# A change to a kernel

A Trainium2 kernel in raw Bass. Each change is traced through the code before it is run; then its result is given, and at the end why.

## The kernel

This version passes the check below. Parts that the changes do not touch are left out, as marked.

~~~python
import math
import numpy as np
import concourse.bass as bass
from concourse import mybir
from contextlib import ExitStack
F32 = mybir.dt.float32
BF16 = mybir.dt.bfloat16
ALU = mybir.AluOpType
ACT = mybir.ActivationFunctionType
AX = mybir.AxisListType
NB, T, D = 8, 256, 128
NT = T // 128
H0 = 8
NLEAF, LW, DEPTH = 256, 16, 8
NCH = NLEAF * LW // 128
DI, NS, DTR, KC = 256, 16, 64, 4
# ... lines 17 to 20 left out
BIG = 1e30
LN_EPS = 1e-5
class Count:
    def __init__(self, sem, per, credit=0):
        self.sem, self.per, self.credit = sem, per, credit
    def at(self, it, k, lag=0):
        return it * self.per + (k + self.credit - lag)
# ... lines 28 to 30 left out
        self.filled = [ctx.enter_context(nc.semaphore(f"filled{b}")) for b in range(8)]
        self.drained = [ctx.enter_context(nc.semaphore(f"drained{b}")) for b in range(8)]
# ... lines 33 to 35 left out
        self.banks, self.iterations, self.at = banks, iterations, {}
# ... lines 37 to 42 left out
    def out(self, name):
        return self.banks.ps[:, self.at[name][0], :]
    def free(self, it, name):
        b, _, before = self.at[name]
        return self.banks.drained[b], it * self.nd[b] + (self.banks.base_drained[b] + before + 1)
    def filled(self, it, name):
        b, n, _ = self.at[name]
        return self.banks.filled[b], it * self.nf[b] + (self.banks.base_filled[b] + n)
    def sem_filled(self, name):
        return self.banks.filled[self.at[name][0]]
    def sem_drained(self, name):
        return self.banks.drained[self.at[name][0]]
# ... lines 55 to 58 left out
class Core:
    def __init__(self, nc, ctx, dram):
        self.nc, self.ctx, self.dram = nc, ctx, dram
        self.banks = Banks(nc, ctx)
        self.xT = self.sb(ctx, "xT", [128, NB * T])
        self.mod = [self.sb(ctx, f"mod{i}", [128, 6, NB]) for i in range(2)]
        self.mean_w = self.sb(ctx, "mean_w", [128, 128])
        self.ident = self.sb(ctx, "ident", [128, 128])
# ... lines 67 to 69 left out
    def sb(self, ctx, name, shape, dt=F32):
        return ctx.enter_context(self.nc.sbuf_tensor(name, shape, dt))
    def sem(self, name):
        return self.ctx.enter_context(self.nc.semaphore(name))
EPS_LN, EPS_RMS, EPS_TINY, EPS_HALFLOG, EPS_ONE = range(5)
EPS_VALUES = (LN_EPS, 1e-6, 1e-5, 0.5 * math.log(2.0 ** 16), 1.0)
class Norm:
    def __init__(self, core, jobs, name, cent, sq, rs, centered, squared, scaled):
        self.c, self.jobs, self.name = core, jobs, name
        self.cent, self.sq, self.rs = cent, sq, rs
        self.centered, self.squared, self.scaled = centered, squared, scaled
    def pe_mean(self, pe, it, src):
        pe.wait_ge(*self.jobs.free(it, self.name + "mean"))
        self.c.nc.tensor.matmul(self.jobs.out(self.name + "mean")[:, 0:T], self.c.mean_w[:, :], src,
                                               start=True, stop=True).then_inc(self.jobs.sem_filled(self.name + "mean"), 1)
    def pe_var(self, pe, it, k):
        pe.wait_ge(self.squared.sem, self.squared.at(it, k))
        self.pe_var_ready(pe, it)
    def pe_var_ready(self, pe, it):
        pe.wait_ge(*self.jobs.free(it, self.name + "var"))
        self.c.nc.tensor.matmul(self.jobs.out(self.name + "var")[:, 0:T], self.c.mean_w[:, :],
                                               self.sq[:, :], start=True, stop=True).then_inc(self.jobs.sem_filled(self.name + "var"), 1)
    def dve_center(self, dve, it, src):
        dve.wait_ge(*self.jobs.filled(it, self.name + "mean"))
        self.c.nc.vector.tensor_tensor(self.cent[:, :], src,
                                                         self.jobs.out(self.name + "mean")[:, 0:T],
                                                         ALU.subtract).then_inc(self.jobs.sem_drained(self.name + "mean"), 1)
        dve.drain()
        dve.sem_inc(self.centered.sem, 1)
    def act_square(self, act, it, k=1):
        act.wait_ge(self.centered.sem, self.centered.at(it, k))
        self.c.nc.scalar.activation(self.sq[:, :], self.cent[:, :], ACT.Square).then_inc(self.squared.sem, 1)
    def act_root(self, act, it, k, sample=False):
        self.act_square(act, it, k)
        self.act_rsqrt(act, it, sample)
    def act_rsqrt(self, act, it, sample=False):
# ... lines 106 to 118 left out
        last = nc.scalar.activation(self.rs[:, :], self.rs[:, :], ACT.Exp, scale=-0.5)
        last.then_inc(self.jobs.sem_drained(self.name + "var"), 1)
        act.drain()
        act.sem_inc(self.scaled.sem, 1)
def cols(b):
    return bass.ds(b * T, T)
def spread(ap, n, at=1):
# ... lines 126 to 128 left out
def prepare(core):
    nc, d = core.nc, core.dram
    with ExitStack() as ctx:
        sb = lambda *a: core.sb(ctx, *a)
        c = sb("c", [128, 2, NB])
        s = sb("s", [128, 2, NB])
        wmod = sb("wmod", [128, 2, 6 * D])
        sign = sb("sign", [128, 2, NB])
        loads, ready, silu, have_one = (core.sem(n) for n in ("prep_loads", "prep_consts", "prep_silu", "prep_mod"))
        jobs = Jobs(core.banks, [("mod0", 0, 1), ("mod1", 1, 1)], 1)
        with nc.Block() as block:
            @block.sync
            def _(sp):
                for i in range(2):
                    sp.dma_start(c[:, i, :], d[f"c{i}"]).then_inc(loads, 16)
# ... lines 144 to 149 stand in the diff
                for b in range(8):
                    pool.sem_inc(core.banks.drained[b], 1)
                pool.sem_inc(core.one, 1)
                nc.gpsimd.memset(core.mean_w[:, :], 1.0 / D)
# ... lines 154 to 158 left out
            def _(act):
                act.wait_ge(loads, 96)
                nc.scalar.activation(s[:, :, :], c[:, :, :], ACT.Silu).then_inc(silu, 1)
            @block.tensor
            def _(pe):
                pe.wait_ge(silu, 1)
                for i in range(2):
                    pe.wait_ge(*jobs.free(0, f"mod{i}"))
# ... lines 167 to 169 left out
                    last.then_inc(jobs.sem_filled(f"mod{i}"), 1)
            @block.vector
            def _(dve):
                for i in range(2):
                    m = core.mod[i]
                    dve.wait_ge(*jobs.filled(0, f"mod{i}"))
                    nc.vector.tensor_copy(m[:, :, :].rearrange("p a b -> p (a b)"),
                                                       jobs.out(f"mod{i}")[:, 0:6 * NB]).then_inc(jobs.sem_drained(f"mod{i}"), 1)
# ... lines 178 to 191 left out
def attention0(core):
    nc, d = core.nc, core.dram
    with ExitStack() as ctx:
        sb = lambda *a: core.sb(ctx, *a)
# ... lines 196 to 200 left out
        cent, lsq, lrs = sb("cent0", [128, T]), sb("lsq0", [128, T]), sb("lrs0", [128, T])
        V = sb("V0", [128, NT, H0 * D])
        sq, a, bq, c, rq, qk = (sb(n + "0", [128, 2, 2 * T]) for n in ("sq", "a", "bq", "cq", "rq", "qkn"))
        P = sb("P0", [128, 2, 384])
        rd = sb("rd0", [128, 2, T])
        oT = sb("oT0", [128, H0, T])
        loads = core.sem("l0a_loads")
        S = lambda n, per, credit=0: Count(core.sem("l0a_" + n), per, credit)
        centered, squared, scaled, h_ready = S("centered", 1), S("squared", 1), S("scaled", 1), S("h_ready", 1)
        V_ready, sq_ready, ab_ready, c_ready = S("V_ready", 4), S("sq_ready", H0), S("ab_ready", H0), S("c_ready", H0)
        rq_ready, qkn_ready = S("rq_ready", H0), S("qkn_ready", H0, 2)
        P_ready, P_masked = S("P_ready", H0, 2), S("P_masked", H0)
        rd_ready, o_ready = S("rd_ready", H0), S("o_ready", H0, 2)
        plan = [("mean", 6, 1), ("var", 7, 1)] + [(f"V{j}", j % 4, 1) for j in range(4)]
# ... lines 215 to 224 left out
        jobs = Jobs(core.banks, plan, NB)
        norm = Norm(core, jobs, "", cent, lsq, lrs, centered, squared, scaled)
        x = core.xT
        with nc.Block() as block:
# ... lines 229 to 356 left out
            def _(dve):
# ... lines 358 to 360 left out
                with dve.Fori(0, NB) as b:
# ... lines 362 to 398 left out
                    nc.vector.scalar_tensor_tensor(x[:, cols(b)], jobs.out("WO")[:, 0:T],
                                                                core.mod[0][:, 2, bass.ds(b, 1)], x[:, cols(b)],
                                                                ALU.mult, ALU.add).then_inc(jobs.sem_drained("WO"), 1)
# ... lines 402 to 404 left out
class Routed:
    def __init__(self, core, ctx, nets):
        sb = lambda *a: core.sb(ctx, *a)
# ... lines 408 to 413 left out
        self.b2 = [sb(f"b2_{n}", [128, 2 * D]) for n in nets]
        self.loads = core.sem(f"loads_{nets}")
        self.total = 16 * 6 * len(nets)
    def load(self, core, sp):
        for i, n in enumerate(self.nets):
            for part in ("nw", "nb", "w1", "b1", "w2", "b2"):
                dst = {"nw": self.nw, "nb": self.nb, "w1": self.w1, "b1": self.b1, "w2": self.w2, "b2": self.b2}[part][i]
                sp.dma_start(dst[:, :], core.dram[f"{n}_{part}"]).then_inc(self.loads, 16)
def routed0(core):
    nc, R = core.nc, core.routed
    G = 3 * NT
    NP = NCH // 2
    net_of = lambda i: R if i < 3 else F
# ... lines 427 to 468 stand in the diff
                F.load(core, sp)
            @block.tensor
            def _(pe):
                pe.wait_ge(R.loads, R.total)
                pe.wait_ge(consts.sem, 1)
                pe.sem_inc(hid_used.sem, hid_used.credit)
                def route(b, i, src):
                    pe.wait_ge(*jobs.free(b, f"R{i}"))
                    for t in range(NT):
                        o = jobs.out(f"R{i}")[:, t * NLEAF:(t + 1) * NLEAF]
# ... lines 479 to 495 stand in the diff
                        if p < NP:
                            n = f"H{i}.{p}"
                            pe.wait_ge(*jobs.free(b, n))
                            for c in (2 * p, 2 * p + 1):
# ... lines 500 to 578 stand in the diff
                                                        jobs.out(n)[:, (c % 2) * T:(c % 2 + 1) * T], func,
                                                        bias=net_of(i).b1[i % 3][:, c:c + 1])
# ... lines 581 to 621 stand in the diff
                nc.gpsimd.memset(rows1[:, :], 1.0)
                pool.drain()
                nc.gpsimd.affine_select(out=expand[:, :], in_=expand[:, :], compare_op=ALU.is_ge, fill=0.0, base=0,
# ... lines 625 to 627 left out
                                        pattern=[[-1, 16 * 128]], channel_multiplier=LW)
                pool.drain()
                pool.sem_inc(consts.sem, 1)
# ... lines 631 to 642 stand in the diff
                    nc.vector.tensor_copy(two(pa, 1)[:, :, :, 1], bits[:, 0:g, 0:1])
                    nc.vector.tensor_scalar(two(pa, 1)[:, :, :, 0], bits[:, 0:g, 0:1], -1.0, 1.0, ALU.mult, ALU.add)
                    dve.drain()
                    for lv in range(1, DEPTH):
                        n = 2 ** lv
                        src, dst = path[(lv + 1) % 2][:, 0:g, 0:n], two(path[lv % 2], n)
                        nc.vector.tensor_tensor(dst[:, :, :, 1], src, bits[:, 0:g, n - 1:2 * n - 1], ALU.mult)
# ... lines 650 to 665 stand in the diff
                                                           jobs.out(n)[:, (c % 2) * T:(c % 2 + 1) * T],
                                                           net_of(i).b1[i % 3][:, c:c + 1], 0.0, ALU.add, ALU.max)
# ... lines 668 to 717 stand in the diff
    NG = NS // 2
    with ExitStack() as ctx:
        sb = lambda *a: core.sb(ctx, *a)
        win, wx, wdt, wout = sb("win", [128, 2 * DI]), sb("wx", [128, 2, 96]), sb("wdt", [64, DI]), sb("wout", [128, 2, D])
        cw, cb, bdt = sb("convw", [128, 2, KC]), sb("convb", [128, 2]), sb("bdt", [128, 2])
        A, Dp = sb("A", [128, 2, NS]), sb("Dp", [128, 2])
        sel = sb("sel", [96, 2 * NS * 128])
        h = sb("h2", [128, T])
        cent, lsq, lrs = sb("cent2", [128, T]), sb("lsq2", [128, T]), sb("lrs2", [128, T])
# ... lines 727 to 730 left out
        loads = core.sem("l1a_loads")
        S = lambda n, per, credit=0: Count(core.sem("l1a_" + n), per, credit)
        centered, squared, scaled, h_ready = S("centered", 1), S("squared", 1), S("scaled", 1), S("h_ready", 1)
# ... lines 734 to 738 left out
        plan = [("mean", 6, 1), ("var", 7, 1), ("X0", 6, 1), ("X1", 7, 1), ("XD", 6, 1), ("DT", 7, 1), ("Y0", 0, 1), ("Y1", 1, 1)]
# ... lines 740 to 742 left out
        jobs = Jobs(core.banks, plan, NB)
        norm = Norm(core, jobs, "", cent, lsq, lrs, centered, squared, scaled)
        x = core.xT
        flat = lambda ap: ap.rearrange("p a b -> p (a b)")
        with nc.Block() as block:
            @block.sync
            def _(sp):
# ... lines 750 to 755 left out
            def _(pool):
# ... lines 757 to 761 left out
            def _(pe):
# ... lines 763 to 933 left out
        sb = lambda *a: core.sb(ctx, *a)
# ... lines 935 to 945 left out
        cent, lsq, lrs = sb("cent3", [128, T]), sb("lsq3", [128, T]), sb("lrs3", [128, T])
# ... lines 947 to 949 left out
        V = sb("V3", [128, NT, H1 * E1])
# ... lines 951 to 956 left out
        mx, sm = sb("mx3", [128, NT, H1]), sb("sm3", [128, NT, H1])
        oT = sb("oT3", [128, H1 // 2, T])
        gl, hid = sb("gl3", [128, FC, T]), sb("hid3", [128, FC, T])
        loads, consts = core.sem("l1f_loads"), core.sem("l1f_consts")
        S = lambda n, per, credit=0: Count(core.sem("l1f_" + n), per, credit)
# ... lines 962 to 1003 left out
        FRONT, MID, LATE = range(3)
        w_loaded = core.sem("l1f_weights")
        front_ok, values_ok, mid_ok, late_ok = (core.sem(f"l1f_{n}_weights") for n in ("front", "values", "mid", "late"))
        pe_steps = core.sem("l1f_pe_steps")
        qk_used, wv_used, wo_used, w1_used, w2_used = (core.sem(f"l1f_{n}_used") for n in ("wqk", "wv", "wo", "w1", "w2"))
        xs_ready, xv_ready, xs2_ready, V_ready = S("xs", 1), S("xv", 1), S("xs2", 1), S("V", NT)
        sq_ready, ab_ready, c_ready, ss_ready, rn_ready = S("sq", 2 * NT), S("ab", 2 * NT), S("c", 2 * NT, 2), S("ss", 2 * NT), S("rn", 2 * NT)
        qn_ready, t_ready = S("qn", 2 * NT, 2), S("turned", 2 * NT, 2 * NT)
        z_ready, e_ready, rs_ready, p_ready, band_ready = (S(n, NT) for n in ("z", "exps", "sums", "p", "band"))
        o_ready, pc_ready, band2_ready = S("o", NT), S("pc", NT), S("band2", NT, 1)
        centered, squared, scaled, xn_ready = S("centered", 1), S("squared", 1), S("scaled", 1), S("xn", 1)
# ... lines 1015 to 1018 left out
        order = (two(MID, "S0", 5, 4) + [(LATE, "mean", 6)] + Z(0, (0, 1, 2, 7)) + [(LATE, "var", 6)] + Tn(MID, 1, (3, 5, 4, 6))
                 + two(MID, "S1", 3, 5) + two(MID, "V0", 4, 6) + two(MID, "V1", 0, 1)
                 + [(LATE, "F0", 2), (LATE, "F1", 7), (LATE, "F2", 4)] + Z(1, (0, 1, 6, 3)) + Tn(FRONT, 0, (5, 2, 7, 4))
                 + two(MID, "O0", 5, 2) + [(LATE, "OUT2", 4)] + two(MID, "O1", 7, 0) + [(MID, "WO", 1)])
        jobs = Jobs(core.banks, [(n, b, 1) for _, n, b in order], N + 2)
        norm = Norm(core, jobs, "", cent, lsq, lrs, centered, squared, scaled)
        heads_view = lambda ap: ap.rearrange("p (h e) -> p h e", e=EH)
        def every_iteration(eng, body):
            body(0, True, False, False)
            body(1, True, True, False)
            with eng.Fori(2, N) as it:
                body(it, True, True, True)
            body(N, False, True, True)
            body(N + 1, False, False, True)
# ... lines 1033 to 1062 left out
                def skip(part, it):
                    pe.drain()
                    for _, n, b in [o for o in order if o[1] in part]:
                        pe.sem_inc(core.banks.filled[b], 1)
                        pe.sem_inc(core.banks.drained[b], 1)
# ... lines 1068 to 1072 left out
                def turn(it, t, step):
                    for y in range(2):
                        pe.wait_ge(qn_ready.sem, qn_ready.at(step, 2 * t + y + 1))
                        for j in range(2):
                            n = f"T{t}.{y}.{j}"
                            pe.wait_ge(*jobs.free(it, n))
                            for i in range(4):
                                src = qn[:, t, y, 8 * j + 2 * i:8 * j + 2 * i + 2, :, :].rearrange("p h s e -> p (h s e)")
                                last = nc.tensor.transpose(jobs.out(n)[:, i * 128:(i + 1) * 128], src, core.ident[:, :])
                            last.then_inc(jobs.sem_filled(n), 1)
# ... lines 1083 to 1318 left out
                def body(it, front, mid, late):
                    m = it - 1
                    if front:
                        rotary_sum(it, 0, 0)
                        unit(it, 0, 0)
                    if mid:
                        by_sum(m, 0)
                    if front:
                        rotary_sum(it, 0, 1)
                        unit(it, 0, 1)
                    if mid:
                        by_sum(m, 1)
                    if front:
                        rotary_sum(it, 1, 0)
                        unit(it, 1, 0)
                        rotary_sum(it, 1, 1)
                        unit(it, 1, 1)
# ... lines 1336 to 1482 left out
        core = Core(nc, ctx, dram)
# ... lines 1484 to 1543 left out
    pairs = np.arange(0, E1, 2, dtype=f)
# ... lines 1545 to 1547 left out
    scale = np.tile((((pairs + f(0.4 * E1)) / f(1.4 * E1))[None, :] ** ((t - T // 2) / f(W // 2))[:, None]).astype(f), 2)
# ... lines 1549 to 1569 left out
~~~

## The check

Each version is built for the chip and then run in the instruction-level simulator with its race detector on. The run must end, and the outputs must be finite and agree with the reference within bounds. A version can fail by a data race, a semaphore race, a deadlock, NaN or inf, wrong values, a read of memory that it has not written, or a refusal by the build. The simulator fills memory that was never written with NaN and refuses most reads of bytes that still belong to an earlier tile.

## Change 1, to the kernel above

~~~diff
--- before.py
+++ after.py
@@ -144,6 +144,7 @@
                     sp.dma_start(wmod[:, i, :], d[f"wmod{i}"]).then_inc(loads, 16)
                 sp.dma_start(core.xT[:, :], d["xT"]).then_inc(loads, 16)
                 sp.dma_start(core.ident[:, :], d["ident"]).then_inc(loads, 16)
+                core.routed.load(core, sp)
                 sp.wait_ge(loads, 96)
             @block.gpsimd
             def _(pool):
@@ -427,42 +428,47 @@
     with ExitStack() as ctx:
         sb = lambda *a: core.sb(ctx, *a)
         F = Routed(core, ctx, "f")
-        h, xn, yT = (sb(n, [128, T]) for n in ("h1", "xn1", "yT1"))
+        h, xn, yT, yf = (sb(n, [128, T]) for n in ("h1", "xn1", "yT1", "yf1"))
         cent, lsq, lrs = sb("cent1", [128, T]), sb("lsq1", [128, T]), sb("lrs1", [128, T])
         rows1 = sb("rows1", [1, 128])
         expand = sb("expand", [128, 16 * 128], BF16)
         bits, pa, pb = (sb(n, [128, G, NLEAF]) for n in ("bits", "path_a", "path_b"))
-        ohT = sb("ohT", [128, 3, 2 * T])
-        mask = sb("leafmask", [128, 3, 2 * T], BF16)
+        pb3 = sb("path_b3", [128, NT, NLEAF])
+        ohT = sb("ohT", [128, 4, 2 * T])
+        mask = sb("leafmask", [128, 4, 2 * T], BF16)
         hid = sb("hid", [128, 4, 2 * T])
         qkv = sb("qkv1", [128, 3, T])
-        V = sb("V1", [128, T])
-        P, PT = sb("P1", [128, NT, T]), sb("PT1", [128, NT, T])
+        P = sb("P1", [128, NT, T])
         mx, sm, rsm = (sb(n, [128, NT]) for n in ("mx1", "sm1", "rsm1"))
         S = lambda n, per, credit=0: Count(core.sem("l0f_" + n), per, credit)
         centered, squared, scaled = S("centered", 2), S("squared", 2), S("scaled", 2)
-        h_ready, xn_ready, oh_ready, mask_ready, oht_ready = S("h_ready", 1), S("xn_ready", 1), S("onehot", 2), S("mask", 4), S("ohT", 4)
+        h_ready, xn_ready, oh_ready, oh3_ready = (S(n, 1) for n in ("h_ready", "xn_ready", "onehot", "onehot3"))
+        mask_ready, oht_ready, mask3_ready, oht3_ready = S("mask", 3), S("ohT", 3), S("mask3", 1), S("ohT3", 1)
         hid_act, hid_dve, hid_used = S("hid_act", 4 * NP // 2), S("hid_dve", 4 * NP // 2), S("hid_used", 4 * NP, 4)
-        qkv_ready, V_ready, mx_ready, e_ready, P_ready, PT_ready, y_ready = (
-            S("qkv", 3), S("V", 1), S("max", 1), S("exps", 1), S("P", 1), S("PT", 1), S("y", 1))
+        qkv_ready, V_ready, mx_ready, e_ready, P_ready, PT_ready, y_ready, yf_ready = (
+            S("qkv", 3), S("V", 1), S("max", 1), S("exps", 1), S("P", 1), S("PT", 1), S("y", 1), S("yf", 1))
         consts = S("consts", 1)
-        plan = [("mean", 6, 1), ("var", 7, 1), ("xmean", 6, 1), ("xvar", 7, 1)]
-        plan += [(f"R{i}", 6 + i % 2, 1) for i in range(3)] + [(f"T{i}", 6 + (i + 1) % 2, 1) for i in range(3)]
-        ring = 0
-        def net_plan(i):
-            nonlocal ring
-            out = [(f"A{i}", 4 + i % 2, 1)]
+        FRONT, MID, LATE = range(3)
+        order, ring = [], 0
+        for i in range(4):
+            order.append((LATE if i == 3 else MID, f"A{i}", 4 + i % 2))
             for p in range(NP):
-                out.append((f"H{i}.{p}", ring % 4, 1))
+                order.append((LATE if i == 3 else MID, f"H{i}.{p}", ring % 4))
                 ring += 1
-            return out
-        for i in range(3):
-            plan += net_plan(i)
-        plan += [("Vt", 6, 1), ("S", 7, 1), ("PT", 6, 1), ("AV", 7, 1), ("R3", 6, 1), ("T3", 7, 1)] + net_plan(3)
-        jobs = Jobs(core.banks, plan, NB)
+        order += [(MID, "Vt", 6), (MID, "S", 7), (FRONT, "mean", 6), (FRONT, "var", 6), (FRONT, "xmean", 7), (MID, "PT", 6),
+                  (FRONT, "xvar", 7), (MID, "AV", 6), (MID, "R3", 7), (FRONT, "R0", 6), (FRONT, "R1", 7), (FRONT, "R2", 6),
+                  (MID, "T3", 7), (FRONT, "T0", 6), (FRONT, "T1", 7), (FRONT, "T2", 6)]
+        jobs = Jobs(core.banks, [(n, b, 1) for _, n, b in order], NB + 2)
         args = (cent, lsq, lrs, centered, squared, scaled)
         norm, xnorm = Norm(core, jobs, "", *args), Norm(core, jobs, "x", *args)
         x = core.xT
+        def every_iteration(eng, body):
+            body(0, True, False, False)
+            body(1, True, True, False)
+            with eng.Fori(2, NB) as it:
+                body(it, True, True, True)
+            body(NB, False, True, True)
+            body(NB + 1, False, False, True)
         with nc.Block() as block:
             @block.sync
             def _(sp):
@@ -479,17 +485,14 @@
                         nc.tensor.matmul(o, src[:, t * 128:(t + 1) * 128], net_of(i).nw[i % 3][:, :], start=True, stop=False)
                         last = nc.tensor.matmul(o, rows1[:, :], net_of(i).nb[i % 3][:, :], start=False, stop=True)
                     last.then_inc(jobs.sem_filled(f"R{i}"), 1)
-                def turn(b, i, g):
+                def turn(b, i, path, g):
                     pe.wait_ge(*jobs.free(b, f"T{i}"))
                     for lt in range(2):
                         for t in range(NT):
                             last = nc.tensor.transpose(jobs.out(f"T{i}")[:, lt * T + t * 128:lt * T + (t + 1) * 128],
-                                                       pb[:, g + t, lt * 128:(lt + 1) * 128], core.ident[:, :])
+                                                       path[:, g + t, lt * 128:(lt + 1) * 128], core.ident[:, :])
                     last.then_inc(jobs.sem_filled(f"T{i}"), 1)
-                def net(b, i, src):
-                    k = i % 3
-                    pe.wait_ge(mask_ready.sem, mask_ready.at(b, i + 1))
-                    pe.wait_ge(oht_ready.sem, oht_ready.at(b, i + 1))
+                def net(b, i, src, between):
                     acc = jobs.out(f"A{i}")[:, 0:T]
                     pe.wait_ge(*jobs.free(b, f"A{i}"))
                     for p in range(NP + 1):
@@ -500,79 +503,115 @@
                                 o = jobs.out(n)[:, (c % 2) * T:(c % 2 + 1) * T]
                                 lt = c // 16
                                 nc.tensor.matmul(o, expand[:, (c % 16) * 128:(c % 16 + 1) * 128],
-                                                 mask[:, k, lt * T:(lt + 1) * T], start=True, stop=False)
+                                                 mask[:, i, lt * T:(lt + 1) * T], start=True, stop=False)
                                 last = nc.tensor.matmul(o, net_of(i).w1[i % 3][:, c * 128:(c + 1) * 128], src[:, :],
                                                         start=False, stop=True)
                             last.then_inc(jobs.sem_filled(n), 1)
                         if p == 0:
                             for lt in range(2):
-                                nc.tensor.matmul(acc, net_of(i).b2[i % 3][:, lt * D:(lt + 1) * D], ohT[:, k, lt * T:(lt + 1) * T],
+                                nc.tensor.matmul(acc, net_of(i).b2[i % 3][:, lt * D:(lt + 1) * D], ohT[:, i, lt * T:(lt + 1) * T],
                                                  start=(lt == 0), stop=False)
                         else:
                             m = p - 1
                             made = hid_act if m % 2 == 0 else hid_dve
-                            pe.wait_ge(made.sem, made.at(b, i * (NP // 2) + m // 2 + 1))
+                            pe.wait_ge(made.sem, made.at(b - 1, i * (NP // 2) + m // 2 + 1))
                             for c in (2 * m, 2 * m + 1):
                                 last = nc.tensor.matmul(acc, net_of(i).w2[i % 3][:, c * D:(c + 1) * D],
                                                         hid[:, m % 4, (c % 2) * T:(c % 2 + 1) * T],
                                                         start=False, stop=(c == NCH - 1))
                             if m < NP - 1:
                                 last.then_inc(hid_used.sem, 1)
+                        between(p)
                     last.then_inc(jobs.sem_filled(f"A{i}"), 1)
                     pe.sem_inc(hid_used.sem, 1)
-                with pe.Fori(0, NB) as b:
-                    norm.pe_mean(pe, b, x[:, cols(b)])
-                    norm.pe_var(pe, b, 1)
-                    pe.wait_ge(h_ready.sem, h_ready.at(b, 1))
-                    xnorm.pe_mean(pe, b, h[:, :])
-                    xnorm.pe_var(pe, b, 2)
-                    pe.wait_ge(xn_ready.sem, xn_ready.at(b, 1))
-                    for i in range(3):
-                        route(b, i, xn)
-                    pe.wait_ge(oh_ready.sem, oh_ready.at(b, 1))
-                    for i in range(3):
-                        turn(b, i, i * NT)
-                    for i in range(3):
-                        net(b, i, xn)
-                    pe.wait_ge(qkv_ready.sem, qkv_ready.at(b, 3))
-                    pe.wait_ge(*jobs.free(b, "Vt"))
-                    for t in range(NT):
-                        last = nc.tensor.transpose(jobs.out("Vt")[:, t * 128:(t + 1) * 128],
-                                                   qkv[:, 2, t * 128:(t + 1) * 128], core.ident[:, :])
-                    last.then_inc(jobs.sem_filled("Vt"), 1)
-                    pe.wait_ge(*jobs.free(b, "S"))
-                    for t in range(NT):
-                        last = nc.tensor.matmul(jobs.out("S")[:, t * T:(t + 1) * T], qkv[:, 0, t * 128:(t + 1) * 128],
-                                                qkv[:, 1, :], start=True, stop=True)
-                    last.then_inc(jobs.sem_filled("S"), 1)
-                    pe.wait_ge(P_ready.sem, P_ready.at(b, 1))
-                    pe.wait_ge(*jobs.free(b, "PT"))
-                    for kt in range(NT):
+                def small(it, front, mid, p):
+                    m = it - 1
+                    if mid and p == 1:
+                        pe.wait_ge(qkv_ready.sem, qkv_ready.at(m, 3))
+                        pe.wait_ge(*jobs.free(it, "Vt"))
                         for t in range(NT):
-                            last = nc.tensor.transpose(jobs.out("PT")[:, kt * T + t * 128:kt * T + (t + 1) * 128],
-                                                       P[:, t, kt * 128:(kt + 1) * 128], core.ident[:, :])
-                    last.then_inc(jobs.sem_filled("PT"), 1)
-                    pe.wait_ge(PT_ready.sem, PT_ready.at(b, 1))
-                    pe.wait_ge(V_ready.sem, V_ready.at(b, 1))
-                    pe.wait_ge(*jobs.free(b, "AV"))
-                    for kt in range(NT):
-                        last = nc.tensor.matmul(jobs.out("AV")[:, 0:T], V[:, kt * 128:(kt + 1) * 128], PT[:, kt, :],
-                                                start=(kt == 0), stop=(kt == NT - 1))
-                    last.then_inc(jobs.sem_filled("AV"), 1)
-                    pe.wait_ge(y_ready.sem, y_ready.at(b, 1))
-                    pe.wait_ge(F.loads, F.total)
-                    route(b, 3, yT)
-                    pe.wait_ge(oh_ready.sem, oh_ready.at(b, 2))
-                    turn(b, 3, 0)
-                    net(b, 3, yT)
+                            last = nc.tensor.transpose(jobs.out("Vt")[:, t * 128:(t + 1) * 128],
+                                                       qkv[:, 2, t * 128:(t + 1) * 128], core.ident[:, :])
+                        last.then_inc(jobs.sem_filled("Vt"), 1)
+                        pe.wait_ge(*jobs.free(it, "S"))
+                        for t in range(NT):
+                            last = nc.tensor.matmul(jobs.out("S")[:, t * T:(t + 1) * T], qkv[:, 0, t * 128:(t + 1) * 128],
+                                                    qkv[:, 1, :], start=True, stop=True)
+                        last.then_inc(jobs.sem_filled("S"), 1)
+                    if front and p == 2:
+                        norm.pe_mean(pe, it, x[:, bass.ds(it * T, T)])
+                    if front and p == 3:
+                        pe.wait_ge(squared.sem, squared.at(it, 1))
+                        norm.pe_var_ready(pe, it)
+                    if front and p == 6:
+                        pe.wait_ge(h_ready.sem, h_ready.at(it, 1))
+                        xnorm.pe_mean(pe, it, h[:, :])
+                    if mid and p == 7:
+                        pe.wait_ge(P_ready.sem, P_ready.at(m, 1))
+                        pe.wait_ge(*jobs.free(it, "PT"))
+                        for kt in range(NT):
+                            for t in range(NT):
+                                last = nc.tensor.transpose(jobs.out("PT")[:, kt * T + t * 128:kt * T + (t + 1) * 128],
+                                                           P[:, t, kt * 128:(kt + 1) * 128], core.ident[:, :])
+                        last.then_inc(jobs.sem_filled("PT"), 1)
+                    if front and p == 8:
+                        pe.wait_ge(squared.sem, squared.at(it, 2))
+                        xnorm.pe_var_ready(pe, it)
+                    if mid and p == 9:
+                        pe.wait_ge(PT_ready.sem, PT_ready.at(m, 1))
+                        pe.wait_ge(V_ready.sem, V_ready.at(m, 1))
+                        pe.wait_ge(*jobs.free(it, "AV"))
+                        for kt in range(NT):
+                            last = nc.tensor.matmul(jobs.out("AV")[:, 0:T], qkv[:, 2, kt * 128:(kt + 1) * 128], P[:, kt, :],
+                                                    start=(kt == 0), stop=(kt == NT - 1))
+                        last.then_inc(jobs.sem_filled("AV"), 1)
+                    if mid and p == 11:
+                        pe.wait_ge(y_ready.sem, y_ready.at(m, 1))
+                        pe.wait_ge(F.loads, F.total)
+                        route(it, 3, yT)
+                    if front and p == 12:
+                        pe.wait_ge(xn_ready.sem, xn_ready.at(it, 1))
+                        for i in range(3):
+                            route(it, i, xn)
+                    if p == NP:
+                        if mid:
+                            pe.wait_ge(oh3_ready.sem, oh3_ready.at(m, 1))
+                            turn(it, 3, pb3, 0)
+                        if front:
+                            pe.wait_ge(oh_ready.sem, oh_ready.at(it, 1))
+                            for i in range(3):
+                                turn(it, i, pb, i * NT)
+                def body(it, front, mid, late):
+                    if mid:
+                        for i in range(3):
+                            pe.wait_ge(mask_ready.sem, mask_ready.at(it - 1, i + 1))
+                            pe.wait_ge(oht_ready.sem, oht_ready.at(it - 1, i + 1))
+                            net(it, i, xn, lambda p: None)
+                    if late:
+                        pe.wait_ge(mask3_ready.sem, mask3_ready.at(it - 2, 1))
+                        pe.wait_ge(oht3_ready.sem, oht3_ready.at(it - 2, 1))
+                        pe.wait_ge(yf_ready.sem, yf_ready.at(it - 2, 1))
+                        net(it, 3, yf, lambda p: small(it, front, mid, p))
+                    else:
+                        for p in range(NP + 1):
+                            small(it, front, mid, p)
+                    if not (front and mid and late):
+                        pe.drain()
+                        for part, _, b in order:
+                            if not (front, mid, late)[part]:
+                                pe.sem_inc(core.banks.filled[b], 1)
+                                pe.sem_inc(core.banks.drained[b], 1)
+                        if mid and not late:
+                            pe.sem_inc(hid_used.sem, NP)
+                every_iteration(pe, body)
             @block.scalar
             def _(act):
                 act.wait_ge(R.loads, R.total)
                 act.preload_act_table_set("natural_log_exp_and_others")
-                def hidden(b, i, func, pairs):
+                def hidden(b, i, func, pairs, between=None):
                     for p in pairs:
                         n = f"H{i}.{p}"
-                        act.wait_ge(hid_used.sem, hid_used.at(b, i * NP + p + 1, 4))
+                        act.wait_ge(hid_used.sem, hid_used.at(b - 1, i * NP + p + 1, 4))
                         act.wait_ge(*jobs.filled(b, n))
                         for c in (2 * p, 2 * p + 1):
                             last = nc.scalar.activation(hid[:, p % 4, (c % 2) * T:(c % 2 + 1) * T],
@@ -581,41 +620,73 @@
                         last.then_inc(jobs.sem_drained(n), 1)
                         act.drain()
                         act.sem_inc((hid_act if p % 2 == 0 else hid_dve).sem, 1)
-                with act.Fori(0, NB) as b:
-                    norm.act_root(act, b, 1)
-                    xnorm.act_root(act, b, 2, sample=True)
-                    for i in range(3):
-                        act.wait_ge(*jobs.filled(b, f"T{i}"))
-                        nc.scalar.activation(mask[:, i, :], jobs.out(f"T{i}"), ACT.Copy, scale=BIG, bias=-BIG).then_inc(jobs.sem_drained(f"T{i}"), 1)
+                        if between is not None:
+                            between(p)
+                def small(it, front, mid, p):
+                    m = it - 1
+                    if mid and p == 1:
+                        act.wait_ge(*jobs.filled(it, "Vt"))
+                        nc.scalar.activation(qkv[:, 2, :], jobs.out("Vt")[:, 0:T], ACT.Copy).then_inc(jobs.sem_drained("Vt"), 1)
                         act.drain()
-                        act.sem_inc(mask_ready.sem, 1)
-                    for i in range(3):
-                        hidden(b, i, ACT.Relu, range(0, NP, 2))
-                        act.wait_ge(*jobs.filled(b, f"A{i}"))
-                        nc.scalar.activation(qkv[:, i, :], jobs.out(f"A{i}")[:, 0:T], ACT.Copy).then_inc(jobs.sem_drained(f"A{i}"), 1)
+                        act.sem_inc(V_ready.sem, 1)
+                    if front and p == 2:
+                        norm.act_square(act, it, 1)
+                    if p == 3:
+                        act.preload_act_table_set("natural_log_exp_and_others")
+                    if mid and p == 3:
+                        act.wait_ge(mx_ready.sem, mx_ready.at(m, 1))
+                        for t in range(NT):
+                            last = nc.scalar.activation(P[:, t, :], jobs.out("S")[:, t * T:(t + 1) * T], ACT.Exp,
+                                                        scale=1.0 / math.sqrt(D), bias=mx[:, t:t + 1], accum_out=sm[:, t:t + 1])
+                        last.then_inc(jobs.sem_drained("S"), 1)
                         act.drain()
-                        act.sem_inc(qkv_ready.sem, 1)
-                    act.wait_ge(*jobs.filled(b, "Vt"))
-                    nc.scalar.activation(V[:, :], jobs.out("Vt")[:, 0:T], ACT.Copy).then_inc(jobs.sem_drained("Vt"), 1)
-                    act.drain()
-                    act.sem_inc(V_ready.sem, 1)
-                    act.wait_ge(mx_ready.sem, mx_ready.at(b, 1))
-                    for t in range(NT):
-                        last = nc.scalar.activation(P[:, t, :], jobs.out("S")[:, t * T:(t + 1) * T], ACT.Exp,
-                                                    scale=1.0 / math.sqrt(D), bias=mx[:, t:t + 1], accum_out=sm[:, t:t + 1])
-                    last.then_inc(jobs.sem_drained("S"), 1)
-                    act.drain()
-                    act.sem_inc(e_ready.sem, 1)
-                    act.wait_ge(*jobs.filled(b, "PT"))
-                    nc.scalar.activation(PT[:, :, :].rearrange("p a b -> p (a b)"), jobs.out("PT"), ACT.Copy).then_inc(jobs.sem_drained("PT"), 1)
-                    act.drain()
-                    act.sem_inc(PT_ready.sem, 1)
-                    act.wait_ge(*jobs.filled(b, "T3"))
-                    nc.scalar.activation(mask[:, 0, :], jobs.out("T3"), ACT.Copy, scale=BIG, bias=-BIG).then_inc(jobs.sem_drained("T3"), 1)
-                    act.drain()
-                    act.sem_inc(mask_ready.sem, 1)
-                    act.wait_ge(F.loads, F.total)
-                    hidden(b, 3, ACT.Gelu, range(NP))
+                        act.sem_inc(e_ready.sem, 1)
+                    if front and p == 3:
+                        norm.act_rsqrt(act, it)
+                    if front and p == 7:
+                        xnorm.act_square(act, it, 2)
+                    if mid and p == 7:
+                        act.wait_ge(*jobs.filled(it, "PT"))
+                        nc.scalar.activation(P[:, :, :].rearrange("p a b -> p (a b)"), jobs.out("PT"), ACT.Copy)\
+                            .then_inc(jobs.sem_drained("PT"), 1)
+                        act.drain()
+                        act.sem_inc(PT_ready.sem, 1)
+                    if front and p == 8:
+                        act.preload_act_table_set("natural_log_exp_and_others")
+                        xnorm.act_rsqrt(act, it, sample=True)
+                    if p == NP - 1:
+                        if mid:
+                            act.wait_ge(*jobs.filled(it, "T3"))
+                            nc.scalar.activation(mask[:, 3, :], jobs.out("T3"), ACT.Copy, scale=BIG, bias=-BIG)\
+                                .then_inc(jobs.sem_drained("T3"), 1)
+                            act.drain()
+                            act.sem_inc(mask3_ready.sem, 1)
+                        if front:
+                            for i in range(3):
+                                act.wait_ge(*jobs.filled(it, f"T{i}"))
+                                nc.scalar.activation(mask[:, i, :], jobs.out(f"T{i}"), ACT.Copy, scale=BIG, bias=-BIG)\
+                                    .then_inc(jobs.sem_drained(f"T{i}"), 1)
+                                act.drain()
+                                act.sem_inc(mask_ready.sem, 1)
+                def body(it, front, mid, late):
+                    if mid:
+                        for i in range(3):
+                            hidden(it, i, ACT.Relu, range(0, NP, 2))
+                            act.wait_ge(*jobs.filled(it, f"A{i}"))
+                            nc.scalar.activation(qkv[:, i, :], jobs.out(f"A{i}")[:, 0:T], ACT.Copy)\
+                                .then_inc(jobs.sem_drained(f"A{i}"), 1)
+                            act.drain()
+                            act.sem_inc(qkv_ready.sem, 1)
+                    if late:
+                        act.wait_ge(F.loads, F.total)
+                        hidden(it, 3, ACT.Gelu, range(NP), lambda p: small(it, front, mid, p))
+                    else:
+                        for p in range(NP):
+                            small(it, front, mid, p)
+                        if mid:
+                            act.sem_inc(hid_act.sem, NP // 2)
+                            act.sem_inc(hid_dve.sem, NP // 2)
+                every_iteration(act, body)
             @block.gpsimd
             def _(pool):
                 nc.gpsimd.memset(expand[:, :], 1.0)
@@ -631,12 +702,12 @@
             @block.vector
             def _(dve):
                 dve.wait_ge(R.loads, R.total)
-                def decide(b, ids, g):
+                def decide(b, ids, bits, pa, pb, g):
                     for i in ids:
                         dve.wait_ge(*jobs.filled(b, f"R{i}"))
                         k = (i % 3) * NT
                         nc.vector.tensor_scalar(bits[:, k:k + NT, :].rearrange("p a b -> p (a b)"),
-                                                             jobs.out(f"R{i}"), 0.0, None, ALU.is_gt).then_inc(jobs.sem_drained(f"R{i}"), 1)
+                                                jobs.out(f"R{i}"), 0.0, None, ALU.is_gt).then_inc(jobs.sem_drained(f"R{i}"), 1)
                     dve.drain()
                     path = [pa, pb]
                     two = lambda t, n: t[:, 0:g, 0:2 * n].rearrange("p g (n two) -> p g n two", two=2)
@@ -650,16 +721,13 @@
                         dve.drain()
                         nc.vector.tensor_tensor(dst[:, :, :, 0], src, dst[:, :, :, 1], ALU.subtract)
                         dve.drain()
-                    dve.sem_inc(oh_ready.sem, 1)
-                def onehots(b, i):
-                    dve.wait_ge(mask_ready.sem, mask_ready.at(b, i + 1))
-                    nc.vector.tensor_scalar(ohT[:, i % 3, :], mask[:, i % 3, :], 0.0, None, ALU.is_equal)
-                    dve.drain()
-                    dve.sem_inc(oht_ready.sem, 1)
+                def onehots(i):
+                    nc.vector.tensor_scalar(ohT[:, i, :], mask[:, i, :], 0.0, None, ALU.is_equal)
+                    dve.drain()
                 def hidden(b, i):
                     for p in range(1, NP, 2):
                         n = f"H{i}.{p}"
-                        dve.wait_ge(hid_used.sem, hid_used.at(b, i * NP + p + 1, 4))
+                        dve.wait_ge(hid_used.sem, hid_used.at(b - 1, i * NP + p + 1, 4))
                         dve.wait_ge(*jobs.filled(b, n))
                         for c in (2 * p, 2 * p + 1):
                             last = nc.vector.tensor_scalar(hid[:, p % 4, (c % 2) * T:(c % 2 + 1) * T],
@@ -668,50 +736,76 @@
                         last.then_inc(jobs.sem_drained(n), 1)
                         dve.drain()
                         dve.sem_inc(hid_dve.sem, 1)
-                with dve.Fori(0, NB) as b:
-                    norm.dve_center(dve, b, x[:, cols(b)])
-                    dve.wait_ge(scaled.sem, scaled.at(b, 1))
-                    nc.vector.tensor_tensor(cent[:, :], cent[:, :], lrs[:, :], ALU.mult)
-                    dve.drain()
-                    nc.vector.tensor_scalar(h[:, :], cent[:, :], core.mod[0][:, 4, bass.ds(b, 1)],
-                                            core.mod[0][:, 3, bass.ds(b, 1)], ALU.mult, ALU.add)
-                    dve.drain()
-                    dve.sem_inc(h_ready.sem, 1)
-                    xnorm.dve_center(dve, b, h[:, :])
-                    dve.wait_ge(scaled.sem, scaled.at(b, 2))
-                    nc.vector.tensor_tensor(xn[:, :], cent[:, :], lrs[:, :], ALU.mult)
-                    dve.drain()
-                    dve.sem_inc(xn_ready.sem, 1)
-                    decide(b, range(3), G)
-                    for i in range(3):
-                        onehots(b, i)
-                    for i in range(3):
-                        hidden(b, i)
-                    dve.wait_ge(*jobs.filled(b, "S"))
-                    nc.vector.tensor_reduce(mx[:, :], jobs.out("S").rearrange("p (a b) -> p a b", a=NT), axis=AX.X, op=ALU.max)
-                    dve.drain()
-                    nc.vector.tensor_scalar(mx[:, :], mx[:, :], -1.0 / math.sqrt(D), None, ALU.mult)
-                    dve.drain()
-                    dve.sem_inc(mx_ready.sem, 1)
-                    dve.wait_ge(e_ready.sem, e_ready.at(b, 1))
-                    nc.vector.reciprocal(rsm[:, :], sm[:, :])
-                    dve.drain()
-                    for t in range(NT):
-                        nc.vector.tensor_scalar(P[:, t, :], P[:, t, :], rsm[:, t:t + 1], None, ALU.mult)
-                    dve.drain()
-                    dve.sem_inc(P_ready.sem, 1)
-                    dve.wait_ge(*jobs.filled(b, "AV"))
-                    nc.vector.tensor_tensor(yT[:, :], jobs.out("AV")[:, 0:T], xn[:, :], ALU.add).then_inc(jobs.sem_drained("AV"), 1)
-                    dve.drain()
-                    dve.sem_inc(y_ready.sem, 1)
-                    decide(b, (3,), NT)
-                    onehots(b, 3)
-                    dve.wait_ge(*jobs.filled(b, "A3"))
-                    nc.vector.tensor_tensor(cent[:, :], jobs.out("A3")[:, 0:T], yT[:, :], ALU.add).then_inc(jobs.sem_drained("A3"), 1)
-                    dve.drain()
-                    nc.vector.scalar_tensor_tensor(x[:, cols(b)], cent[:, :], core.mod[0][:, 5, bass.ds(b, 1)],
-                                                   x[:, cols(b)], ALU.mult, ALU.add)
-                    dve.drain()
+                def body(it, front, mid, late):
+                    m = it - 1
+                    if mid:
+                        for i in range(3):
+                            hidden(it, i)
+                        dve.wait_ge(*jobs.filled(it, "S"))
+                        nc.vector.tensor_reduce(mx[:, :], jobs.out("S").rearrange("p (a b) -> p a b", a=NT), axis=AX.X, op=ALU.max)
+                        dve.drain()
+                        nc.vector.tensor_scalar(mx[:, :], mx[:, :], -1.0 / math.sqrt(D), None, ALU.mult)
+                        dve.drain()
+                        dve.sem_inc(mx_ready.sem, 1)
+                    if front:
+                        xb = x[:, bass.ds(it * T, T)]
+                        norm.dve_center(dve, it, xb)
+                    if mid:
+                        dve.wait_ge(e_ready.sem, e_ready.at(m, 1))
+                        nc.vector.reciprocal(rsm[:, :], sm[:, :])
+                        dve.drain()
+                        for t in range(NT):
+                            nc.vector.tensor_scalar(P[:, t, :], P[:, t, :], rsm[:, t:t + 1], None, ALU.mult)
+                        dve.drain()
+                        dve.sem_inc(P_ready.sem, 1)
+                    if front:
+                        dve.wait_ge(scaled.sem, scaled.at(it, 1))
+                        nc.vector.tensor_tensor(cent[:, :], cent[:, :], lrs[:, :], ALU.mult)
+                        dve.drain()
+                        nc.vector.tensor_scalar(h[:, :], cent[:, :], core.mod[0][:, 4, bass.ds(it, 1)],
+                                                core.mod[0][:, 3, bass.ds(it, 1)], ALU.mult, ALU.add)
+                        dve.drain()
+                        dve.sem_inc(h_ready.sem, 1)
+                        xnorm.dve_center(dve, it, h[:, :])
+                    if mid:
+                        dve.wait_ge(*jobs.filled(it, "AV"))
+                        nc.vector.tensor_tensor(yT[:, :], jobs.out("AV")[:, 0:T], xn[:, :], ALU.add)\
+                            .then_inc(jobs.sem_drained("AV"), 1)
+                        dve.drain()
+                        dve.sem_inc(y_ready.sem, 1)
+                    if front:
+                        dve.wait_ge(scaled.sem, scaled.at(it, 2))
+                        nc.vector.tensor_tensor(xn[:, :], cent[:, :], lrs[:, :], ALU.mult)
+                        dve.drain()
+                        dve.sem_inc(xn_ready.sem, 1)
+                    if mid:
+                        decide(it, (3,), bits, pa, pb3, NT)
+                        dve.sem_inc(oh3_ready.sem, 1)
+                    if front:
+                        decide(it, range(3), bits, pa, pb, G)
+                        dve.sem_inc(oh_ready.sem, 1)
+                    if late:
+                        b = it - 2
+                        dve.wait_ge(*jobs.filled(it, "A3"))
+                        nc.vector.tensor_tensor(lsq[:, :], jobs.out("A3")[:, 0:T], yf[:, :], ALU.add)\
+                            .then_inc(jobs.sem_drained("A3"), 1)
+                        dve.drain()
+                        xb = x[:, bass.ds(b * T, T)]
+                        nc.vector.scalar_tensor_tensor(xb, lsq[:, :], core.mod[0][:, 5, bass.ds(b, 1)], xb, ALU.mult, ALU.add)
+                        dve.drain()
+                    if front:
+                        for i in range(3):
+                            dve.wait_ge(mask_ready.sem, mask_ready.at(it, i + 1))
+                            onehots(i)
+                            dve.sem_inc(oht_ready.sem, 1)
+                    if mid:
+                        nc.vector.tensor_copy(yf[:, :], yT[:, :])
+                        dve.drain()
+                        dve.sem_inc(yf_ready.sem, 1)
+                        dve.wait_ge(mask3_ready.sem, mask3_ready.at(m, 1))
+                        onehots(3)
+                        dve.sem_inc(oht3_ready.sem, 1)
+                every_iteration(dve, body)
         jobs.close()
 def mamba1(core):
     nc, d = core.nc, core.dram
~~~

### Trace

1. Hunks in order.
 - `prepare` sync gains `core.routed.load(core, sp)`: 18 DMAs into the R weight tiles, +288 on `R.loads`.
 - `routed0` set-up: adds `yf1` and `path_b3`, widens `ohT` and `leafmask` from 3 to 4 slots, drops `V1` and `PT1`, splits the ready counters, adds a new `order` over banks 0 to 7, `NB + 2` iterations and `every_iteration`.
 - PE: `turn` takes a path, `net` takes `between`, the straight loop becomes `small` plus `body`, and skipped jobs are credited at the end of `body`.
 - ACT: the same split; V goes into `qkv[:, 2, :]`, PT into `P`, with two table preloads.
 - DVE: `decide` gets arguments and `onehots` loses one; `body` interleaves front, mid and late; `lsq` and `yf` carry the residual.

2. Space in `routed0`. `Routed` constructor shapes are partly left out. From use, and taking F32, one net is 1024+1024+16384+128+16384+1024 = 35968 bytes, and four are 143872. Local tiles:
 - four [128,T] tiles 4096, `cent/lsq/lrs` 3072, `rows1` 512, `expand` 4096
 - `bits/pa/pb` 18432, `pb3` 2048, `ohT` 8192, `mask` 4096
 - `hid` 8192, `qkv` 3072, `P` 2048, statistics 24
 These give 57880. Core tiles printed are 8192+384+1024 = 9600. The total is 211352 against the about 208 KiB usable that the Trainium skill's SBUF page gives. The sum fits by about 1,500 bytes, if the hidden tiles are small.

3. The load in `prepare`. No removed line increments `R.loads`, while the earlier code already met `pe.wait_ge(R.loads, R.total)`, with R.total = 16*6*3 = 288. Some unprinted load of R therefore remains, and the total rises to 576. Does this make two writes of the same bytes unordered? The DMA page says two DMAs on one queue are not ordered in completion. The site of the other load and any wait before it are left out, so this stays a possible race.

4. ACT and DVE hidden counters. At it=1 the first hidden wait is `hid_used.at(0, 1, 4)` = 0+1+4-4 = 1, below the credit of 4. Three nets add 48, and `pe.sem_inc(hid_used.sem, NP)` adds 16, so the sum is 64 per iteration. `hid_act` gets 3*8 from ACT plus 8, giving 32, and `hid_dve` gets 24 from DVE plus 8 from ACT. Can the ACT increment of `hid_dve` overtake DVE? ACT first waits `filled(A2)`, which PE raises only after consuming DVE's last odd pair. That closes it.

5. Tiles across iterations.
 - `yf` is overwritten at the end of DVE's mid part. In a middle trip the old `yf` is read by `net(3)` and by the `lsq` addition, and DVE waits `filled(it, "A3")` first.
 - `lsq` is reused by late after `scaled.at(it, 2)`, so ACT and the variance matmul are done with it.
 - `mask[:, 3]` is rewritten after T3 is filled. PE issues that turn after every mask matmul of `net(3)`, and the TensorE page states that matmuls complete in program order.
 - `qkv[:, 2]` is written by ACT after Vt is filled.
 These close.

6. Steady trip, it=2, bank 6. The order is Vt, mean, var, PT, AV, R0, R2, T0, T2. PE issues p=1 Vt, p=2 mean, p=3 var, p=7 PT, p=9 AV, p=12 R0 and R2, p=16 T0 and T2. Bank 7 is S, xmean, xvar, R3, R1, T3, T1. PE gives p=1, 6, 8, 11, 12, 16, 16. Both match. Can ACT and PE block each other? ACT signals pair p before `between(p)`, and PE at step p consumes pair p-1, so even ACT's p=15 wait for T3 leaves PE free to reach p=16. No cycle in this trip.

7. First trip, `body(0, True, False, False)`. Question: does the front find its bank counts when the mid jobs ahead of it in `order` do not run? Write D for `base_drained[6]` and F for `base_filled[6]`.
 - The pool credit `pool.sem_inc(core.banks.drained[b], 1)` puts the free value at D+1 once earlier phases are drained. This agrees with the `+ 1` in `free`.
 - `at["mean"]` holds the bank, the fill index and the drains before it. The unpacking names this `b, _, before`. The lines that fill `at` are left out, but the shared counters run through the plan of each bank, and step 6 shows Vt is the job before mean in bank 6. So before = 1.
 - `free(0, "mean")` is therefore drained[6] >= 0 + D + 1 + 1 = D+2.

8. PE at it=0. `if mid` and `if late` are false, so PE runs `for p in range(NP + 1): small(it, front, mid, p)`. p=0 does nothing. p=1 needs mid. p=2 calls `norm.pe_mean`, whose first line is `pe.wait_ge(*self.jobs.free(it, self.name + "mean"))`, a wait for D+2 while the semaphore holds D+1.

9. Who could raise drained[6]?
 - The Vt credit exists, in `for part, _, b in order: ... pe.sem_inc(core.banks.drained[b], 1)`, but it stands after the p loop, on PE itself, behind the blocked wait.
 - ACT at it=0 passes p=1 without work, since mid is false, and at p=2 `norm.act_square` waits for `centered` = 1.
 - DVE skips mid, then `norm.dve_center` waits for filled mean, F+2, before its drain increment and before `centered`.
 - The printed Pool code only builds `expand` and `rows1` and signals `consts`.
 Nobody increments it. PE waits on its own later instruction, and ACT and DVE wait on PE.

10. Does another reading of `before` save it? If skipped jobs were not counted, the steady trip would let mean into bank 6 before Vt is drained, and the end-of-body credits would be surplus. Those credits, one filled and one drained for each job, show the counts include skipped jobs. Bank 7 repeats the fault, with xmean behind S. At it=8 the front is skipped and PT sits behind mean and var in bank 6, credited only at the end, so the tail would stop too.

11. Weighing. The wait at it=0 can never be met, on any schedule. The repeated load of R is earlier in time, but whether it is a race rests on unprinted lines and on how same-queue writes are judged. The sums of steps 2 and 4 hold. The forecast is a hang in `routed0`, with PE at the first `pe_mean`; a data race on the R weights is the second possibility.

Verdict before the run: it deadlocks (chance of passing: 3 in 100).

### Result

The version failed with a data race.

~~~text
RaceCondition: Single-core race (core 0)
WRITE(nw_q) without proper synchronization with prior op WRITE(nw_q) that updates loads_qkv to 16, but this WRITE only waited on loads_qkv >= 0. Both are SDMA packets (numbered per (queue, engine) ring, over the whole run, in the order their producers registered them): prior is packets on HWDGE queue of SP (qSPDynamicHW) engines 0,1,2,3,4,5,6,7,8,9,10,11,12,13,14,15 (#6 on engine 0); current is packets on HWDGE queue of SP (qSPDynamicHW) engines 0,1,2,3,4,5,6,7,8,9,10,11,12,13,14,15 (#34 on engine 0): same ring (engine 0), but no packet from #6 up to (not including) #34 carries DMB or WB, and  [cut]
Prior Instruction I-58 :  SP DMACopy out=[dt.float32@nw_q_set:[[256, 128], [1, 256]]] in=[dt.float32@in_q_nw_set:[[256, 128], [1, 256]]] queue=qSPDynamicHW mode=Copy oob_is_err=True cce_op=AluOpType.bypass single_packet=False ant_dge_precooked=True  update:S[loads_qkv]+=16
Current Instruction I-190 :  SP DMACopy out=[dt.float32@nw_q_set:[[256, 128], [1, 256]]] in=[dt.float32@in_q_nw_set:[[256, 128], [1, 256]]] queue=qSPDynamicHW mode=Copy oob_is_err=True cce_op=AluOpType.bypass single_packet=False ant_dge_precooked=True  update:S[loads_qkv]+=16
~~~

## Trying a fix

Step 3 found the race: packet #6 (I-58) is the added load in `prepare`, #34 (I-190) likely an unprinted one; both write `nw_q`. The added line goes. Steps 7 to 10 found the hidden hang, so skipped jobs, and the last trip's `hid_*` counts, are credited in place.

~~~diff
--- before.py
+++ after.py
@@ -145,5 +145,4 @@
                 sp.dma_start(core.xT[:, :], d["xT"]).then_inc(loads, 16)
                 sp.dma_start(core.ident[:, :], d["ident"]).then_inc(loads, 16)
-                core.routed.load(core, sp)
                 sp.wait_ge(loads, 96)
             @block.gpsimd
@@ -525,6 +524,18 @@
                     last.then_inc(jobs.sem_filled(f"A{i}"), 1)
                     pe.sem_inc(hid_used.sem, 1)
+                nets = [n for _, n, b in order if b < 6]
+                steps = {1: ("Vt", "S"), 2: ("mean",), 3: ("var",), 6: ("xmean",), 7: ("PT",), 8: ("xvar",), 9: ("AV",),
+                         11: ("R3",), 12: ("R0", "R1", "R2"), NP: ("T3", "T0", "T1", "T2")}
+                def skip(part, names):
+                    picked = [b for k, n, b in order if k == part and n in names]
+                    if picked:
+                        pe.drain()
+                        for b in picked:
+                            pe.sem_inc(core.banks.filled[b], 1)
+                            pe.sem_inc(core.banks.drained[b], 1)
                 def small(it, front, mid, p):
                     m = it - 1
+                    if not mid:
+                        skip(MID, steps.get(p, ()))
                     if mid and p == 1:
                         pe.wait_ge(qkv_ready.sem, qkv_ready.at(m, 3))
@@ -582,4 +593,6 @@
                             for i in range(3):
                                 turn(it, i, pb, i * NT)
+                    if not front:
+                        skip(FRONT, steps.get(p, ()))
                 def body(it, front, mid, late):
                     if mid:
@@ -588,4 +601,8 @@
                             pe.wait_ge(oht_ready.sem, oht_ready.at(it - 1, i + 1))
                             net(it, i, xn, lambda p: None)
+                    else:
+                        skip(MID, nets)
+                        if late:
+                            pe.sem_inc(hid_used.sem, 3 * NP)
                     if late:
                         pe.wait_ge(mask3_ready.sem, mask3_ready.at(it - 2, 1))
@@ -596,11 +613,7 @@
                         for p in range(NP + 1):
                             small(it, front, mid, p)
-                    if not (front and mid and late):
-                        pe.drain()
-                        for part, _, b in order:
-                            if not (front, mid, late)[part]:
-                                pe.sem_inc(core.banks.filled[b], 1)
-                                pe.sem_inc(core.banks.drained[b], 1)
-                        if mid and not late:
+                    if not late:
+                        skip(LATE, nets)
+                        if mid:
                             pe.sem_inc(hid_used.sem, NP)
                 every_iteration(pe, body)
@@ -680,4 +693,7 @@
                     if late:
                         act.wait_ge(F.loads, F.total)
+                        if not mid:
+                            act.sem_inc(hid_act.sem, 3 * NP // 2)
+                            act.sem_inc(hid_dve.sem, 3 * NP // 2)
                         hidden(it, 3, ACT.Gelu, range(NP), lambda p: small(it, front, mid, p))
                     else:
~~~

One load of the R weights remains, so the second write is gone. Each skipped job is now credited at its place in its bank, which frees `mean` on trip 0 and `PT` on trip 8. On trip 9 the credits of 48, 24 and 24 meet the waits of net 3. The totals per trip stay equal. The risks are an ordering fault in the table preloads or a semaphore race between a credit and an older wait. Chance of passing: 76 in 100.

The patched version passed the check.

The run confirms that the patched version passes in the simulator; it was not run on a chip. Deleting the added load cures the race but gives up the load of the R weights in `prepare`. That one load remains, and where it stands, is inferred from the waits and the message, since its line is not printed. "The totals per trip stay equal" holds for the bank counters only: on trip 9 the additions to `hid_used`, `hid_act` and `hid_dve` rise by 48, 24 and 24. The text before the patch credits "Steps 7 to 10" and then mends "the last trip's `hid_*` counts", which those steps did not find. Neither the credits in place nor the `hid_*` credits were tested alone, so their need follows from the code only.

## Why change 1 failed

The DMA page of the Trainium skill gives the rule: only the full completion count orders a dependent DMA, and a shared queue does not. Before the change one load, whose line is left out, appears to have been the only write of these tiles, so no second write needed ordering. The message shows that the second write had waited only for `loads_qkv >= 0`. `sp.wait_ge(loads, 96)` counts another semaphore.

Chip harm is unclear. Both DMAs write identical bytes, so the overwrite alone changes no value. However, 576 increments would reach a counter awaited at 288, and the page warns that DMAs in flight on one semaphore can satisfy a wait early.

The trace in hindsight. Step 3 reached the fault and left it as "a possible race". Step 11 ranked it second, on "how same-queue writes are judged", which the DMA page cited in step 3 already answers. Its other ground, the unprinted lines, was sound. `prepare` also precedes the stage where the hang was placed.

The deadlock of steps 7 to 10 follows from the printed code if `at` counts the skipped jobs. The race stopped the first run before it could show, and no run had the race removed and the credits left at the end, so no run displayed the hang.

Step 4 balanced `hid_act` without visiting it=9. There `net` waits for `hid_act` 8\*32+24+1 = 281, but eight mid iterations give 256. `hid_used` starts at 4 and gains 64 for each of it=1 to 8, reaching 516, while the first wait needs 8\*64+48+1 = 561. This is a further hang. The sums of step 4 are right for it=1 to 8 but do not reach it=9, so step 11 relies on them too far. On the same trip, if `at` counts the skipped jobs, PE would stop even earlier, at the wait for `A3`: it stands behind the skipped `A1` in bank 5, whose credit came only at the end of `body`. The patched version adds 48 to `hid_used` and 24 to each of `hid_act` and `hid_dve` before these waits. The sum in step 2 recounts correctly as 211352.

To carry over. When a change adds a load of tiles that the passing code already waits for, and removes none, count the increments against the awaited total and look for a wait on that load's own semaphore between the two writes. Sharing a queue does not order them, and a fault in an earlier stage ranks ahead of a later hang. When trips skip jobs, recount each shared counter on the first and the last trip as well.
